# A change to a kernel

A Trainium2 kernel in Tile for eight cores. Each change is traced through the code before it is run; then its result is given, and at the end why.

## The reference

~~~python
import numpy as np
import jax
import jax.numpy as jnp
def _softmax(x, axis=-1):
    return jax.nn.softmax(x, axis=axis)
def _gelu(x):
    return jax.nn.gelu(x, approximate=True)
def _silu(x):
    return jax.nn.silu(x)
def _sigmoid(x):
    return jax.nn.sigmoid(x)
def _layernorm(x, axis=-1, eps=1e-05):
    m = jnp.mean(x, axis=axis, keepdims=True)
    v = jnp.var(x, axis=axis, keepdims=True)
    return (x - m) / jnp.sqrt(v + eps)
def _scatter_add(tgt, idx, src, axis=0):
    return tgt.at[idx].add(src)
def _segment_sum(src, seg, n):
    return jax.ops.segment_sum(src, seg, n)
kernel_name = 'mk_adj_preln_d2_adj_r2_c40eba'
def setup_float32(seed: int=0):
    np.random.seed(seed)
    _w = jnp.asarray
    def _rec_inputs():
        import jax
        import jax.numpy as jnp
        _gk = jax.random.key(0)
        x = -0.0002037 + 1 * jax.random.normal(jax.random.fold_in(_gk, 1), (5000, 128), jnp.float32)
        _a = jax.random.bernoulli(jax.random.fold_in(_gk, 2), 0.0032, (5000, 5000))
        _af = _a.astype(jnp.float32)
        adj = _af
        return (x, adj)
    x, adj = _rec_inputs()
    def _L0_gnn_setup():
        import jax, jax.numpy as jnp
        import numpy as np
        N = 5000
        F = 128
        C = 16
        AL = 0.1
        EPS = 1e-12
        key = jax.random.key(0)
        k1, k2, k3, k4 = jax.random.split(key, 4)
        A = (jax.random.uniform(k1, (N, N)) > 0.99).astype(jnp.float32)
        x = jax.random.normal(k2, (N, F), dtype=jnp.float32)
        h0 = jax.random.normal(k3, (N, F), dtype=jnp.float32)
        labels = jax.random.randint(k4, (N,), 0, C)
        y = jax.nn.one_hot(labels, C, dtype=jnp.float32)
        return {'input': x, 'A': A, 'h0': h0, 'y': y}
    _L0_gnn_all = _L0_gnn_setup()
    _L0_gnn_in = {k: v for k, v in _L0_gnn_all.items() if k in ('h0', 'y')}
    del _L0_gnn_all
    def _L1_gnn_setup():
        import jax, jax.numpy as jnp
        import numpy as np
        N = 4096
        D = 128
        ALPHA = 0.2
        NEG_INF = -9000000000000000.0
        key = jax.random.key(0)
        k1, k2, k3, k4, k5, k6 = jax.random.split(key, 6)
        inputs = jax.random.normal(k1, (N, D), dtype=jnp.float32)
        adj = (jax.random.uniform(k2, (N, N)) < 32.0 / N).astype(jnp.float32)
        adj = jnp.maximum(adj, jnp.eye(N, dtype=jnp.float32))
        cmt_weight = jax.random.uniform(k3, (N, 1), dtype=jnp.float32)
        W = jax.random.normal(k4, (D, D), dtype=jnp.float32) * (1.0 / np.sqrt(D))
        a1 = jax.random.normal(k5, (D, 1), dtype=jnp.float32) * 0.1
        a2 = jax.random.normal(k6, (D, 1), dtype=jnp.float32) * 0.1
        return {'inputs': inputs, 'adj': adj, 'cmt_weight': cmt_weight, 'W': W, 'a1': a1, 'a2': a2}
    _L1_gnn_all = _L1_gnn_setup()
    _L1_gnn_in = {k: v for k, v in _L1_gnn_all.items() if k in ('cmt_weight', 'W', 'a1', 'a2')}
    del _L1_gnn_all
    return {'x': x, 'adj': adj, 'L0_gnn_h0': _L0_gnn_in['h0'], 'L0_gnn_y': _L0_gnn_in['y'], 'L1_gnn_cmt_weight': _L1_gnn_in['cmt_weight'], 'L1_gnn_W': _L1_gnn_in['W'], 'L1_gnn_a1': _L1_gnn_in['a1'], 'L1_gnn_a2': _L1_gnn_in['a2']}
def reference_float32(x, adj, L0_gnn_h0, L0_gnn_y, L1_gnn_cmt_weight, L1_gnn_W, L1_gnn_a1, L1_gnn_a2):
    import jax
    import jax.numpy as jnp
    def _L0_gnn_ref(input, A, h0, y):
        import jax, jax.numpy as jnp
        import numpy as np
        N = 5000
        F = 128
        C = 16
        AL = 0.1
        EPS = 1e-12
        adj = A * (y @ y.T)
        row_l1 = jnp.maximum(jnp.sum(jnp.abs(adj), axis=1, keepdims=True), EPS)
        adj = adj / row_l1
        support = adj @ input
        return (1.0 - AL) * support + AL * h0
    def _L1_gnn_ref(inputs, adj, cmt_weight, W, a1, a2):
        import jax, jax.numpy as jnp
        import numpy as np
        N = 4096
        D = 128
        ALPHA = 0.2
        NEG_INF = -9000000000000000.0
        Wh = inputs @ W
        f1 = Wh @ a1
        f2 = Wh @ a2
        e = jax.nn.leaky_relu(f1 + f2.T, negative_slope=ALPHA)
        scores = jnp.where(adj > 0, e, NEG_INF)
        att = jax.nn.softmax(scores, axis=-1)
        node_out = jax.nn.relu(att @ Wh)
        return node_out
    h = jnp.maximum(_layernorm(x, axis=-1), 0.0)
    x = x + _L0_gnn_ref(h, adj, L0_gnn_h0, L0_gnn_y)
    h = jnp.maximum(_layernorm(x, axis=-1), 0.0)
    x = x + _L1_gnn_ref(h, adj, L1_gnn_cmt_weight, L1_gnn_W, L1_gnn_a1, L1_gnn_a2)
    return x
_drawn_inputs = setup_float32
def setup_float32(seed=0):
    import zlib
    import numpy as np
    out = dict(_drawn_inputs(seed))
    spreads = {}
    factors = {'L1_gnn_a1': 3.676}
    for name, (base, spread) in spreads.items():
        noise = np.random.default_rng([zlib.crc32(name.encode()), seed]).standard_normal(out[name].shape)
        drawn = base * np.exp(spread * noise) if base else spread * noise
        out[name] = jnp.asarray(drawn.astype(out[name].dtype))
    for name, factor in factors.items():
        out[name] = (out[name] * factor).astype(out[name].dtype)
    return out
def setup_inputs():
    return {k: jnp.asarray(v).astype(jnp.bfloat16) for k, v in setup_float32(0).items()}
def reference(**inputs):
    out = reference_float32(**{k: v.astype(jnp.float32) for k, v in inputs.items()})
    return jax.tree.map(lambda v: v.astype(jnp.bfloat16), out)
~~~

## The kernel

This version passes the check below.

~~~python
import math
from contextlib import ExitStack
import concourse.bass as bass
from concourse import mybir
from concourse.masks import make_identity
AF = mybir.ActivationFunctionType
ALU = mybir.AluOpType
AX = mybir.AxisListType
BF = mybir.dt.bfloat16
F32 = mybir.dt.float32
U16 = mybir.dt.uint16
ET = mybir.EngineType
N, D, C = 5000, 128, 16
NT, NB, P = 40, 5, 128
NR = 8
TAIL = N - P
DUP = NT * P - N
PW = 136
HW_ = PW // 2
F0 = 40.0
RMAX = math.exp(0.8 * F0)
EPS = 1e-5
TINY = 1e-30
RW = 64
E1 = 3
def input_shard_spec():
    return {}
def kernel(tc, ins, outs):
    nc = tc.nc
    V, S, G, T = nc.vector, nc.scalar, nc.gpsimd, nc.tensor
    x, adj, h0, y = ins["x"], ins["adj"], ins["L0_gnn_h0"], ins["L0_gnn_y"]
    W, a1, a2 = ins["L1_gnn_W"], ins["L1_gnn_a1"], ins["L1_gnn_a2"]
    out = outs[0]
    pid = nc.partition_id()
    base4 = nc.s_assert_within(pid * 640 + 4 * P - (pid // 7) * DUP, 0, TAIL,
                               skip_runtime_bounds_check_because="4480 + 512 - 120 is the largest value, at pid 7")
    def row0(b):
        return pid * 640 + b * P if b < 4 else base4
    with (
        tc.sbuf_pool(name="cst", bufs=1) as cst,
        tc.sbuf_pool(name="big", bufs=1) as big,
        tc.sbuf_pool(name="sml", bufs=2) as sml,
        tc.tile_pool(name="drm", bufs=1, space=bass.MemoryType.DRAM) as drm,
        tc.psum_pool(name="pst", bufs=1) as pst,
        ExitStack() as late,
        ExitStack() as early,
    ):
        xs = big.tile([P, NB, D], BF, name="xs")
        hown = cst.tile([P, NB, D], BF, name="hown")
        at = big.tile([P, NB, NT, P], BF, name="at")
        ph1 = early.enter_context(tc.sbuf_pool(name="ph1", bufs=1))
        h = ph1.tile([P, NT, D], BF, name="h")
        attn = cst.tile([P, NB, P], BF, name="attn")
        yt = cst.tile([P, NT, 32], BF, name="yt")
        wn = cst.tile([P, D], BF, name="wn")
        av = cst.tile([P, 2], BF, name="av")
        h0s = cst.tile([P, NB, D], BF, name="h0s")
        V.memset(yt[:], 0.0)
        nc.sync.dma_start(out=xs[:, 0:4, :], in_=x[bass.ds(row0(0), 4 * P), :].rearrange("(b p) f -> p b f", p=P))
        nc.sync.dma_start(out=xs[:, 4, :], in_=x[bass.ds(row0(4), P), :])
        nc.scalar.dma_start(out=yt[:, 0:NT - 1, 0:C], in_=y[0:(NT - 1) * P, :].rearrange("(t p) c -> p t c", p=P))
        nc.scalar.dma_start(out=yt[:, NT - 1, 0:C], in_=y[TAIL:N, :])
        G.dma_start(out=wn[:], in_=W[:, :])
        G.dma_start(out=av[:, 0:1], in_=a2[:, :])
        G.dma_start(out=av[:, 1:2], in_=a1[:, :])
        S.preload_act_table_set("natural_log_exp_and_others")
        def load_at(b, lo, hi):
            nc.sync.dma_start_transpose(out=at[:, b, lo:hi, :], in_=adj[bass.ds(row0(b), P), lo * P:hi * P])
        load_at(0, 0, NT - 1)
        nc.sync.dma_start(out=attn[:, 0:4, :], in_=adj[bass.ds(row0(0), 4 * P), TAIL:N].rearrange("(b p) f -> p b f", p=P))
        nc.sync.dma_start(out=attn[:, 4, :], in_=adj[bass.ds(row0(4), P), TAIL:N])
        nc.sync.dma_start(out=h0s[:, 0:4, :], in_=h0[bass.ds(row0(0), 4 * P), :].rearrange("(b p) f -> p b f", p=P))
        nc.sync.dma_start(out=h0s[:, 4, :], in_=h0[bass.ds(row0(4), P), :])
        ident = cst.tile([P, P], BF, name="ident")
        make_identity(nc, ident[:])
        tn = cst.tile([P, P], BF, name="tn")
        V.memset(tn[:], TINY * N / P)
        onesb = cst.tile([P, P], BF, name="onesb")
        V.memset(onesb[:], 1.0)
        epst = cst.tile([P, 1], F32, name="epst")
        V.memset(epst[:], EPS)
        negone = cst.tile([P, 1], F32, name="negone")
        V.memset(negone[:], -1.0)
        val = cst.tile([P, NT], BF, name="val")
        V.memset(val[:], 1.0)
        V.memset(val[0:DUP, NT - 1:NT], 0.0)
        vlast = cst.tile([P, RW], BF, name="vlast")
        V.memset(vlast[:], 1.0)
        V.memset(vlast[0:DUP, :], 0.0)
        vown = cst.tile([P, NB], F32, name="vown")
        V.tensor_copy(out=vown[:], in_=val[:, bass.ds(pid * NB, NB)])
        y4 = cst.tile([P, 10, P], BF, name="y4")
        own4 = cst.tile([P, NB, P], BF, name="own4")
        wcat = cst.tile([P, D + 2], BF, name="wcat")
        xh = cst.tile([P, NB, D], F32, name="xh")
        x1 = cst.tile([P, NB, D], F32, name="x1")
        x1p = cst.tile([P, NB, D], F32, name="x1p")
        x1d = drm.tile([NB * P, D], F32, name="x1d")
        payf = [cst.tile([P, n, HW_], F32, name=f"payf{k}") for k, n in enumerate((E1, NB - E1))]
        every = [big.tile([P, NR, n, HW_], F32, name=f"every{k}") for k, n in enumerate((E1, NB - E1))]
        for t in payf:
            G.memset(t[:], 0.0)
        rrow = cst.tile([P, NB, P], BF, name="rrow")
        fin = [cst.tile([P, n, D], BF, name=f"fin{k}") for k, n in enumerate((3, 2))]
        free = at[:].rearrange("p b t i -> p (b t i)")
        gath = [free[:, 0:3072].rearrange("p (r b f) -> p r b f", r=NR, f=D),
                free[:, 3072:5120].rearrange("p (r b f) -> p r b f", r=NR, f=D)]
        gv = free[:, 5120:11520].rearrange("p (k n) -> p k n", n=NB * P)
        xwv = free[:, 11520:23040].rearrange("p (k n) -> p k n", n=NB * P)
        rlv = free[:, 23040:25600].rearrange("p (k n) -> p k n", n=NB * P)
        mk = big.tile([P, NT, NB, P], BF, name="mk")
        with tc.psum_pool(name="psA", bufs=1) as psA, tc.psum_pool(name="psS", bufs=1) as psS:
            def y_prep():
                for q0, q1 in ((0, 8), (8, 10)):
                    tp = psA.tile([P, 8, P], BF, name="acc", bufs=2)
                    for q in range(q0, q1):
                        T.transpose(tp[:, q - q0, :], yt[:, 4 * q:4 * q + 4, :].rearrange("p a c -> p (a c)"), ident[:])
                    S.activation(out=y4[:, q0:q1, :], in_=tp[:, 0:q1 - q0, :], func=AF.Copy)
                yown = cst.tile([P, NB, 4, 32], BF, name="yown")
                V.tensor_copy(out=yown[:], in_=yt[:, bass.ds(pid * NB, NB), None, :].to_broadcast([P, NB, 4, 32]))
                tp = psA.tile([P, 8, P], BF, name="acc", bufs=2)
                for b in range(NB):
                    T.transpose(tp[:, b, :], yown[:, b, :, :].rearrange("p a c -> p (a c)"), ident[:])
                S.activation(out=own4[:], in_=tp[:, 0:NB, :], func=AF.Copy)
            def w_prep():
                tp = psA.tile([P, 8, P], BF, name="acc", bufs=2)
                T.transpose(tp[:, 0, :], wn[:], ident[:])
                wt = cst.tile([P, P], BF, name="wt")
                V.tensor_copy(out=wt[:], in_=tp[:, 0, :])
                tpf = psA.tile([P, 2], F32, name="acc", bufs=2)
                T.matmul(tpf[:], lhsT=wt[:], rhs=av[:], start=True, stop=True)
                V.tensor_copy(out=wcat[:, 0:D], in_=wn[:])
                V.tensor_copy(out=wcat[:, D:D + 2], in_=tpf[:])
            def tail_prep():
                tp = psA.tile([P, 8, P], BF, name="acc", bufs=2)
                for b in range(NB):
                    T.transpose(tp[:, b, :], attn[:, b, :], ident[:])
                V.tensor_copy(out=at[:, :, NT - 1, :], in_=tp[:, 0:NB, :])
            def warm(n):
                wm = psA.tile([P, D], F32, name="acc", bufs=2)
                for _ in range(n):
                    T.matmul(wm[:], lhsT=ident[:], rhs=onesb[:], start=True, stop=True)
            def ln_own():
                st = sml.tile([P, NB, 6], F32, name="st")
                for t in range(NB):
                    V.bn_stats(out=st[:, t, :], in_=xs[:, t, :])
                mv = sml.tile([P, 4, NB], F32, name="mv")
                s, d, m2, _ = (mv[:, k, :] for k in range(4))
                V.tensor_tensor(out=d, in0=st[:, :, 1], in1=st[:, :, 4], op=ALU.subtract)
                V.tensor_tensor(out=m2, in0=st[:, :, 2], in1=st[:, :, 5], op=ALU.add)
                V.tensor_tensor(out=s, in0=st[:, :, 1], in1=st[:, :, 4], op=ALU.add)
                V.tensor_tensor(out=d, in0=d, in1=d, op=ALU.mult)
                V.scalar_tensor_tensor(out=m2, in0=d, scalar=32.0, in1=m2, op0=ALU.mult, op1=ALU.add)
                rs = sml.tile([P, NB], F32, name="rs")
                S.activation(out=rs[:], in_=m2, func=AF.Ln, scale=1.0 / D, bias=epst[:])
                S.activation(out=rs[:], in_=rs[:], func=AF.Exp, scale=-0.5)
                V.tensor_tensor(out=rs[:], in0=rs[:], in1=vown[:], op=ALU.mult)
                nmr = sml.tile([P, NB], F32, name="nmr")
                V.scalar_tensor_tensor(out=nmr[:], in0=s, scalar=-0.5, in1=rs[:], op0=ALU.mult, op1=ALU.mult)
                for t in range(NB):
                    if t < 3:
                        V.tensor_scalar(out=hown[:, t, :], in0=xs[:, t, :], scalar1=rs[:, t:t + 1],
                                        scalar2=nmr[:, t:t + 1], op0=ALU.mult, op1=ALU.add)
                    else:
                        S.activation(out=hown[:, t, :], in_=xs[:, t, :], func=AF.Relu,
                                     scale=rs[:, t:t + 1], bias=nmr[:, t:t + 1])
                V.tensor_scalar(out=hown[:, 0:3, :], in0=hown[:, 0:3, :], scalar1=0.0, scalar2=None, op0=ALU.max)
            LAG = 4
            THIRDS = ((0, 3, 7), (3, 6, 19), (6, 10, 34))
            tiles = {}
            ct = pst.tile([P, 3, 136], F32, name="ct")
            rsums = psA.tile([P, 8, RW], F32, name="rsums")
            def scores(b, t, mid=lambda: None):
                q0, q1, _ = THIRDS[t]
                ss = ph1.tile([P, 16, P], BF, name="ss", bufs=LAG + 2)
                ab = ph1.tile([P, 16, P], BF, name="ab", bufs=LAG)
                tiles[b, t] = ss, ab
                sp = [psS.tile([P, 4, P], F32, name=f"sp{g}") for g in range(4)]
                def half(gs):
                    for q in range(q0, q1):
                        for g in gs:
                            T.matmul(sp[g][:, q - q0, :], lhsT=y4[32 * g:32 * g + 32, q, :],
                                     rhs=own4[32 * g:32 * g + 32, b, :], start=True, stop=True,
                                     tile_position=(32 * g, 0))
                    for g in gs:
                        S.activation(out=ss[:, g:4 * (q1 - q0):4, :], in_=sp[g][:, 0:q1 - q0, :], func=AF.Copy)
                half((0, 1))
                mid()
                half((2, 3))
            def mult(b, t):
                q0, q1, p0 = THIRDS[t]
                ss, ab = tiles[b, t]
                n, k = 4 * (q1 - q0), p0 - 4 * q0
                G.tensor_tensor(out=ss[:, k:n, :], in0=ss[:, k:n, :], in1=at[:, b, p0:4 * q1, :], op=ALU.mult)
                V.tensor_tensor(out=ss[:, 0:k, :], in0=ss[:, 0:k, :], in1=at[:, b, 4 * q0:p0, :], op=ALU.mult)
            def absol(b, t, part):
                q0, q1, p0 = THIRDS[t]
                ss, ab = tiles[b, t]
                n, k = 4 * (q1 - q0), p0 - 4 * q0
                lo, hi = ((0, k), (k, n))[part]
                V.tensor_scalar(out=ab[:, lo:hi, :].bitcast(U16), in0=ss[:, lo:hi, :].bitcast(U16),
                                scalar1=0x7FFF, scalar2=None, op0=ALU.bitwise_and)
            def prod(b, t):
                q0, q1, _ = THIRDS[t]
                ss, ab = tiles[b, t]
                if t == 0:
                    tiles[b] = psA.tile([P, D], F32, name="acc", bufs=2), rsums[:, b, :]
                for j in range(4 * q0, 4 * q1):
                    T.matmul(tiles[b][0][:], lhsT=ss[:, j - 4 * q0, :], rhs=h[:, j, :], start=(j == 0), stop=(j == NT - 1))
            def rowsum(b, t):
                q0, q1, _ = THIRDS[t]
                ss, ab = tiles[b, t]
                for j in range(4 * q0, 4 * q1):
                    T.matmul(tiles[b][1], lhsT=ab[:, j - 4 * q0, :], rhs=vlast[:] if j == NT - 1 else onesb[:, 0:RW], start=(j == 0), stop=(j == NT - 1))
            def chain(b):
                acc, rsum = tiles[b]
                ri = sml.tile([P, 1], F32, name="ri")
                st = sml.tile([P, 6], F32, name="st2")
                mv = sml.tile([P, 2], F32, name="mv2")
                rs = sml.tile([P, 1], F32, name="rs2")
                rs8 = sml.tile([P, 2], F32, name="rs8")
                rsv = sml.tile([P, 1], F32, name="rsv")
                rsb = sml.tile([P, 1], BF, name="rsb")
                z = sml.tile([P, D], BF, name="z")
                zt = sml.tile([P, P], BF, name="zt")
                r = sml.tile([P, 1], F32, name="r")
                dd = sml.tile([P, 1], F32, name="dd")
                dg = sml.tile([P, P], BF, name="dg")
                pk, bb = (0, b) if b < E1 else (1, b - E1)
                pay = payf[pk][:].bitcast(BF)
                pf = payf[pk][:, bb, D // 2 + 1:D // 2 + 4]
                cb = ct[:, b % 3, :]
                wp = cb[:, 0:D + 2]
                def s0():
                    V.tensor_scalar(out=ri[:], in0=rsum[:, 0:1], scalar1=1e-12, scalar2=1.0 / 0.9, op0=ALU.max, op1=ALU.mult)
                def s1():
                    V.reciprocal(out=ri[:], in_=ri[:])
                def s2():
                    V.scalar_tensor_tensor(out=x1[:, b, :], in0=acc[:], scalar=ri[:], in1=xh[:, b, :],
                                           op0=ALU.mult, op1=ALU.add)
                    nc.sync.dma_start(out=x1d[b * P:(b + 1) * P, :], in_=x1[:, b, :])
                def s3():
                    V.bn_stats(out=st[:], in_=x1[:, b, :])
                def s4():
                    V.bn_aggr(out=mv[:], in_=st[:])
                def s4a():
                    S.activation(out=rs[:], in_=mv[:, 1:2], func=AF.Ln, bias=epst[:])
                    S.activation(out=rs[:], in_=rs[:], func=AF.Exp, scale=-0.5)
                def s5():
                    V.tensor_scalar(out=z[:], in0=x1[:, b, :], scalar1=mv[:, 0:1], scalar2=0.0, op0=ALU.subtract, op1=ALU.max)
                def s5a():
                    V.tensor_scalar(out=rs8[:, 0:1], in0=rs[:], scalar1=0.8, scalar2=None, op0=ALU.mult)
                    V.tensor_scalar(out=rs8[:, 1:2], in0=rs[:], scalar1=0.2, scalar2=None, op0=ALU.mult)
                    V.tensor_tensor(out=rsv[:], in0=rs[:], in1=vown[:, b:b + 1], op=ALU.mult)
                    V.tensor_tensor(out=rsb[:], in0=rs[:], in1=vown[:, b:b + 1], op=ALU.mult)
                def s6():
                    T.transpose(cb.bitcast(BF)[:, 0:P], z[:], ident[:])
                def s6a():
                    V.tensor_copy(out=zt[:], in_=cb.bitcast(BF)[:, 0:P])
                def s7():
                    T.matmul(wp, lhsT=zt[:], rhs=wcat[:], start=True, stop=True)
                    T.matmul(cb[:, D + 2:D + 3], lhsT=z[:], rhs=rsb[:], start=True, stop=True)
                def s7b():
                    S.activation(out=dd[:], in_=wp[:, D:D + 1], func=AF.Exp, scale=rs8[:, 1:2])
                    S.activation(out=r[:], in_=wp[:, D + 1:D + 2], func=AF.Exp, scale=rs8[:, 0:1])
                    S.activation(out=pf[:, 1:2], in_=wp[:, D:D + 1], func=AF.Exp, scale=rs8[:, 0:1])
                def s7a():
                    V.tensor_scalar(out=pay[:, bb, 0:D], in0=wp[:, 0:D], scalar1=rsv[:], scalar2=dd[:], op0=ALU.mult, op1=ALU.mult)
                    V.tensor_scalar(out=pay[:, bb, D:D + 1], in0=dd[:], scalar1=vown[:, b:b + 1], scalar2=None, op0=ALU.mult)
                    V.tensor_scalar(out=pf[:, 0:1], in0=wp[:, D:D + 1], scalar1=rs[:], scalar2=None, op0=ALU.mult)
                    V.tensor_copy(out=pf[:, 2:3], in_=cb[:, D + 2:D + 3])
                def s8():
                    V.tensor_scalar(out=r[:], in0=r[:], scalar1=RMAX, scalar2=None, op0=ALU.min)
                    V.tensor_scalar(out=dg[:], in0=ident[:], scalar1=r[:], scalar2=None, op0=ALU.mult)
                def s9():
                    T.matmul(cb[:, 0:P], lhsT=onesb[:], rhs=dg[:], start=True, stop=True)
                def s9a():
                    S.activation(out=rrow[:, b, :], in_=cb[:, 0:P], func=AF.Copy)
                return {(1, "v"): s0, (1, "a"): s1, (1, "b"): s2, (1, "c"): s3, (2, "v"): s4, (2, "a"): s5,
                        (3, "m"): s4a, (3, "q"): s6, (3, "c"): s5a, (4, "v"): s6a, (5, "m"): s7, (5, "e"): s7b,
                        (6, "v"): s7a, (6, "a"): s8, (7, "q"): s9, (8, "m"): s9a}
            live = []
            def slot(i, name):
                for i0, c in live:
                    if (i - i0, name) in c:
                        c[i - i0, name]()
            def mask(b, t):
                lo, hi = 4 * THIRDS[t][0], 4 * THIRDS[t][1]
                V.tensor_scalar(out=mk[:, lo:hi, b, :], in0=at[:, b, lo:hi, :], scalar1=0.0, scalar2=None, op0=ALU.is_gt)
            def gprep(b, eng):
                eng.tensor_tensor(out=gv[:, 0:NR, b * P:(b + 1) * P], in0=mk[:, 4::NB, b, :],
                                  in1=rrow[:, b, None, :].to_broadcast([P, NR, P]), op=ALU.mult)
                eng.tensor_tensor(out=gv[:, NR:NR + 2, b * P:(b + 1) * P], in0=mk[:, 3 * NB + 2::4 * NB, b, :],
                                  in1=rrow[:, b, None, :].to_broadcast([P, 2, P]), op=ALU.mult)
            with tc.manual_schedule(engines={ET.PE, ET.Activation, ET.DVE, ET.Pool}):
                ln_own()
                y_prep()
                w_prep()
                with tc.collective(replica_groups=[list(range(8))], shared_outs=[h[:]], sems=1) as ch:
                    ch.remote_dma_broadcast_einops(h[:].rearrange("p (r b) f -> p r b f", r=NR), hown[:],
                                                   remote_sem=ch.sems[0], repeat="R p b f -> S p R b f")
                    ch.wait_inc(ch.sems[0], 16, acquire=[h[:]])
                for b in range(1, NB):
                    cuts = (0, NT - 1) if b < NB - 1 else (0, 24, NT - 1)
                    for lo, hi in zip(cuts, cuts[1:]):
                        load_at(b, lo, hi)
                order = [(b, t) for b in range(NB) for t in range(3)]
                def send(k):
                    cc.remote_dma_broadcast_einops(every[k][:], payf[k][:], remote_sem=cc.sems[k], repeat="R p b f -> S p R b f")
                last = len(order)
                made = 0
                for i in range(last + LAG + 9):
                    lag = LAG if i < 8 else 3 if i < 11 else 2
                    done = []
                    while made < min(i - lag + 1, last):
                        done.append(order[made])
                        made += 1
                    def mid():
                        slot(i, "m")
                        for d in done:
                            prod(*d)
                    if i < last:
                        scores(*order[i], mid=mid)
                    else:
                        mid()
                    for d in done:
                        rowsum(*d)
                    if i == 2:
                        tail_prep()
                    if i == 3:
                        V.scalar_tensor_tensor(out=xh[:], in0=h0s[:], scalar=0.1, in1=xs[:], op0=ALU.mult, op1=ALU.add)
                    slot(i, "p")
                    slot(i, "v")
                    slot(i, "e")
                    if i < last:
                        mult(*order[i])
                    slot(i, "a")
                    if i < last:
                        absol(*order[i], 0)
                    slot(i, "b")
                    if 1 <= i < last + 1:
                        absol(*order[i - 1], 1)
                        mask(*order[i - 1])
                    slot(i, "c")
                    live += [(i, chain(b)) for b, t in done if t == 2]
                    slot(i, "q")
                    if i == last:
                        cc = late.enter_context(tc.collective(
                            replica_groups=[list(range(8))], shared_outs=[t[:] for t in every] + gath, sems=4))
                    if i == 17:
                        send(0)
                    if i == 16:
                        gprep(0, G)
                    if i == 17:
                        gprep(1, G)
                    if i == 20:
                        gprep(2, G)
                    if i == 22:
                        send(1)
                    if i == 23:
                        gprep(3, V)
                gprep(4, V)
            nc.sync.dma_start(out=x1p[:], in_=x1d[:].rearrange("(p b) f -> p b f", b=NB))
        with tc.psum_pool(name="ps2", bufs=1, reuse_waits="tile") as ps2:
            for k in range(2):
                cc.wait_inc(cc.sems[k], 16, acquire=[every[k][:]])
            accs = ps2.tile([P, NB, 512], F32, name="accs")
            started = set()
            def gather_rows(w, r, k, t):
                for b in range(NB):
                    T.matmul(accs[:, b, 0:D + 1], lhsT=w[:, b::NB], rhs=every[k][:].bitcast(BF)[:, r, t, 0:D + 1],
                             start=(b not in started), stop=False)
                    started.add(b)
            rr = rrow[:].rearrange("p b i -> p (b i)")
            nx = nr = 0
            for k, n in enumerate((E1, NB - E1)):
                for r in range(NR):
                    for t in range(n):
                        jt = r * NB + k * E1 + t
                        mj = mk[:, jt, :, :].rearrange("p b i -> p (b i)")
                        e = every[k][:, r, t, D // 2 + 2:D // 2 + 3]
                        if k * E1 + t == 4 or (k * E1 + t == 2 and r in (3, 7)):
                            g = gv[:, r if k else NR + r // 4, :]
                            w = rlv[:, nr % 4, :]
                            nr += 1
                            S.activation(out=w, in_=g, func=AF.Relu, scale=e, bias=negone[:])
                            gather_rows(mj, r, k, t)
                        else:
                            w = xwv[:, nx % 18, :]
                            nx += 1
                            V.tensor_scalar(out=w, in0=rr, scalar1=e, scalar2=1.0, op0=ALU.mult, op1=ALU.max)
                            eng = G if k * E1 + t == 1 or (k and r in (1, 4, 6)) else V
                            eng.tensor_tensor(out=w, in0=w, in1=mj, op=ALU.mult)
                        gather_rows(w, r, k, t)
            ut = cst.tile([P, 2], F32, name="ut")
            for k in range(2):
                V.tensor_reduce(out=ut[:, k:k + 1], in_=every[k][:, :, :, D // 2 + 3], axis=AX.XY, op=ALU.add)
            V.tensor_tensor(out=ut[:, 0:1], in0=ut[:, 0:1], in1=ut[:, 1:2], op=ALU.add)
            utb = cst.tile([P, P], BF, name="utb")
            V.tensor_scalar(out=utb[:], in0=onesb[:], scalar1=ut[:, 0:1], scalar2=TINY, op0=ALU.mult, op1=ALU.mult)
            for b in range(NB):
                T.matmul(accs[:, b, 0:D], lhsT=utb[:], rhs=wn[:], start=False, stop=False)
                T.matmul(accs[:, b, D:D + 1], lhsT=tn[:], rhs=onesb[:, 0:1], start=False, stop=True)
            rd = cst.tile([P, NB], F32, name="rd")
            for k, (b0, b1) in enumerate(((0, 3), (3, 5))):
                V.reciprocal(out=rd[:, b0:b1], in_=accs[:, b0:b1, D])
                nu = sml.tile([P, 3, D], F32, name="nu")
                for b in range(b0, b1):
                    S.activation(out=nu[:, b - b0, :], in_=accs[:, b, 0:D], func=AF.Relu, scale=rd[:, b:b + 1])
                V.tensor_tensor(out=fin[k][:], in0=nu[:, 0:b1 - b0, :], in1=x1p[:, b0:b1, :], op=ALU.add)
                cc.remote_dma_broadcast_einops(gath[k], fin[k][:], remote_sem=cc.sems[2 + k], repeat="R p b f -> S p R b f")
            for k, (b0, b1) in enumerate(((0, 3), (3, 5))):
                cc.wait_inc(cc.sems[2 + k], 16, acquire=[gath[k]])
                nb = b1 - b0
                eng = (nc.sync, nc.scalar)[k]
                eng.dma_start(out=out[0:7 * 640, :].rearrange("(r p b) f -> p r b f", r=7, b=NB)[:, :, b0:b1, :],
                              in_=gath[k][:, 0:7, :, :])
                eng.dma_start(out=out[4480:4990, :].rearrange("(p b) f -> p b f", b=NB)[:, b0:b1, :],
                              in_=gath[k][0:102, 7, :, :])
                if k == 0:
                    eng.dma_start(out=out[4990:4992, :][None], in_=gath[k][102:103, 7, 0:2, :])
                    eng.dma_start(out=out[4992:4993, :][None], in_=gath[k][126:127, 7, 2:3, :])
                else:
                    eng.dma_start(out=out[4993:4995, :][None], in_=gath[k][126:127, 7, 0:2, :])
                eng.dma_start(out=out[4995:5000, :][None][:, b0:b1, :], in_=gath[k][127:128, 7, :, :])
~~~

## The check

Each version is built for the chip and then run in the instruction-level simulator with its race detector on. The run must end, and the outputs must be finite and agree with the reference within bounds. A version can fail by a data race, a semaphore race, a deadlock, NaN or inf, wrong values, a read of memory that it has not written, or a refusal by the build. The simulator fills memory that was never written with NaN and refuses most reads of bytes that still belong to an earlier tile. Tile gives a tile its slot at its first write; tiles of one tag take their slots in the order in which the code first writes them, while other ready work may be reordered; a deadlock over slots is found when the kernel is built.

## Change 1, to the kernel above

~~~diff
--- before.py
+++ after.py
@@ -106,8 +106,8 @@
         gath = [free[:, 0:3072].rearrange("p (r b f) -> p r b f", r=NR, f=D),
                 free[:, 3072:5120].rearrange("p (r b f) -> p r b f", r=NR, f=D)]
         gv = free[:, 5120:11520].rearrange("p (k n) -> p k n", n=NB * P)
-        xwv = free[:, 11520:23040].rearrange("p (k n) -> p k n", n=NB * P)
-        rlv = free[:, 23040:25600].rearrange("p (k n) -> p k n", n=NB * P)
+        xwv = free[:, 11520:19200].rearrange("p (k n) -> p k n", n=NB * P)
+        rlv = free[:, 19200:25600].rearrange("p (k n) -> p k n", n=NB * P)
         mk = big.tile([P, NT, NB, P], BF, name="mk")
         with tc.psum_pool(name="psA", bufs=1) as psA, tc.psum_pool(name="psS", bufs=1) as psS:
             def y_prep():
@@ -187,14 +187,17 @@
                 half((0, 1))
                 mid()
                 half((2, 3))
+            def share(b, t):
+                q0, q1, p0 = THIRDS[t]
+                return q0, q1, p0 + 3 * (b == NB - 1 and t == 2)
             def mult(b, t):
-                q0, q1, p0 = THIRDS[t]
+                q0, q1, p0 = share(b, t)
                 ss, ab = tiles[b, t]
                 n, k = 4 * (q1 - q0), p0 - 4 * q0
                 G.tensor_tensor(out=ss[:, k:n, :], in0=ss[:, k:n, :], in1=at[:, b, p0:4 * q1, :], op=ALU.mult)
                 V.tensor_tensor(out=ss[:, 0:k, :], in0=ss[:, 0:k, :], in1=at[:, b, 4 * q0:p0, :], op=ALU.mult)
             def absol(b, t, part):
-                q0, q1, p0 = THIRDS[t]
+                q0, q1, p0 = share(b, t)
                 ss, ab = tiles[b, t]
                 n, k = 4 * (q1 - q0), p0 - 4 * q0
                 lo, hi = ((0, k), (k, n))[part]
@@ -229,8 +232,12 @@
                 pk, bb = (0, b) if b < E1 else (1, b - E1)
                 pay = payf[pk][:].bitcast(BF)
                 pf = payf[pk][:, bb, D // 2 + 1:D // 2 + 4]
-                cb = ct[:, b % 3, :]
-                wp = cb[:, 0:D + 2]
+                held = {}
+                def bank():
+                    if not held:
+                        cb = ct[:, b, :] if b < 3 else psS.tile([P, 512], F32, name=f"sp{b - 3}")
+                        held.update(cb=cb, wp=cb[:, 0:D + 2])
+                    return held["cb"], held["wp"]
                 def s0():
                     V.tensor_scalar(out=ri[:], in0=rsum[:, 0:1], scalar1=1e-12, scalar2=1.0 / 0.9, op0=ALU.max, op1=ALU.mult)
                 def s1():
@@ -254,17 +261,22 @@
                     V.tensor_tensor(out=rsv[:], in0=rs[:], in1=vown[:, b:b + 1], op=ALU.mult)
                     V.tensor_tensor(out=rsb[:], in0=rs[:], in1=vown[:, b:b + 1], op=ALU.mult)
                 def s6():
-                    T.transpose(cb.bitcast(BF)[:, 0:P], z[:], ident[:])
+                    cb, wp = bank()
+                    T.transpose(cb[:, 0:P // 2].bitcast(BF), z[:], ident[:])
                 def s6a():
-                    V.tensor_copy(out=zt[:], in_=cb.bitcast(BF)[:, 0:P])
+                    cb, wp = bank()
+                    V.tensor_copy(out=zt[:], in_=cb[:, 0:P // 2].bitcast(BF))
                 def s7():
+                    cb, wp = bank()
                     T.matmul(wp, lhsT=zt[:], rhs=wcat[:], start=True, stop=True)
                     T.matmul(cb[:, D + 2:D + 3], lhsT=z[:], rhs=rsb[:], start=True, stop=True)
                 def s7b():
+                    cb, wp = bank()
                     S.activation(out=dd[:], in_=wp[:, D:D + 1], func=AF.Exp, scale=rs8[:, 1:2])
                     S.activation(out=r[:], in_=wp[:, D + 1:D + 2], func=AF.Exp, scale=rs8[:, 0:1])
                     S.activation(out=pf[:, 1:2], in_=wp[:, D:D + 1], func=AF.Exp, scale=rs8[:, 0:1])
                 def s7a():
+                    cb, wp = bank()
                     V.tensor_scalar(out=pay[:, bb, 0:D], in0=wp[:, 0:D], scalar1=rsv[:], scalar2=dd[:], op0=ALU.mult, op1=ALU.mult)
                     V.tensor_scalar(out=pay[:, bb, D:D + 1], in0=dd[:], scalar1=vown[:, b:b + 1], scalar2=None, op0=ALU.mult)
                     V.tensor_scalar(out=pf[:, 0:1], in0=wp[:, D:D + 1], scalar1=rs[:], scalar2=None, op0=ALU.mult)
@@ -273,8 +285,10 @@
                     V.tensor_scalar(out=r[:], in0=r[:], scalar1=RMAX, scalar2=None, op0=ALU.min)
                     V.tensor_scalar(out=dg[:], in0=ident[:], scalar1=r[:], scalar2=None, op0=ALU.mult)
                 def s9():
+                    cb, wp = bank()
                     T.matmul(cb[:, 0:P], lhsT=onesb[:], rhs=dg[:], start=True, stop=True)
                 def s9a():
+                    cb, wp = bank()
                     S.activation(out=rrow[:, b, :], in_=cb[:, 0:P], func=AF.Copy)
                 return {(1, "v"): s0, (1, "a"): s1, (1, "b"): s2, (1, "c"): s3, (2, "v"): s4, (2, "a"): s5,
                         (3, "m"): s4a, (3, "q"): s6, (3, "c"): s5a, (4, "v"): s6a, (5, "m"): s7, (5, "e"): s7b,
@@ -340,7 +354,8 @@
                     slot(i, "b")
                     if 1 <= i < last + 1:
                         absol(*order[i - 1], 1)
-                        mask(*order[i - 1])
+                        if i < last - 1:
+                            mask(*order[i - 1])
                     slot(i, "c")
                     live += [(i, chain(b)) for b, t in done if t == 2]
                     slot(i, "q")
@@ -357,6 +372,9 @@
                         gprep(2, G)
                     if i == 22:
                         send(1)
+                    if i == 21:
+                        mask(*order[last - 2])
+                        mask(*order[last - 1])
                     if i == 23:
                         gprep(3, V)
                 gprep(4, V)
@@ -381,12 +399,12 @@
                         e = every[k][:, r, t, D // 2 + 2:D // 2 + 3]
                         if k * E1 + t == 4 or (k * E1 + t == 2 and r in (3, 7)):
                             g = gv[:, r if k else NR + r // 4, :]
-                            w = rlv[:, nr % 4, :]
+                            w = rlv[:, nr, :]
                             nr += 1
                             S.activation(out=w, in_=g, func=AF.Relu, scale=e, bias=negone[:])
                             gather_rows(mj, r, k, t)
                         else:
-                            w = xwv[:, nx % 18, :]
+                            w = xwv[:, nx % 12, :]
                             nx += 1
                             V.tensor_scalar(out=w, in0=rr, scalar1=e, scalar2=1.0, op0=ALU.mult, op1=ALU.max)
                             eng = G if k * E1 + t == 1 or (k and r in (1, 4, 6)) else V
~~~

### Trace

1. Hunks in the diff's order.
 - `xwv` becomes `free[:, 11520:19200]` and `rlv` becomes `free[:, 19200:25600]`, both views of `at`.
 - `share(b, t)` is new. `mult` and `absol` take their split from it (`ss`, `ab`, `at`).
 - `cb` and `wp` become a lazy `bank()`: `ct` for b below 3, else a `psS` tile with tag `sp0` or `sp1`.
 - `s6` to `s9a`, apart from `s8`, call `bank()`, and the transpose view becomes `cb[:, 0:P // 2].bitcast(BF)`.
 - The in-loop `mask` runs only for `i < last - 1`; two masks move to `i == 21`.
 - `rlv` is indexed by `nr`, and `xwv` by `nx % 12`.

2. Do the views and indices fit? `at` has 5*40*128 = 25600 elements per partition. `xwv` holds 7680/640 = 12 rows and `rlv` 6400/640 = 10 rows. `nr` rises for k=0, t=2 with r in (3, 7), which is 2 times, and for k=1, t=1 with all 8 r. That makes 10 uses, indices 0 to 9. `nx` counts 30 and wraps at 12, so use 12 rewrites row 0. Tile records the PE reads of row 0 from `gather_rows(w, r, k, t)` as earlier accesses of the same `at` bytes, so the rewrite waits for them. No index leaves its view.

3. Which blocks of `at` do the views now cover? Block b occupies 5120*b to 5120*(b+1). `gath` covers block 0, `gv` block 1 and 1280 elements of block 2, `xwv` the rest of block 2 and block 3 up to 19200, and `rlv` the end of block 3 and all of block 4. Block 4 is what the delayed masks read, which makes their order against `rlv` the question for step 6.

4. Does the split agree everywhere? For (4, 2), q0=6, q1=10 and p0=34+3=37, so n=16 and k=13. Pool multiplies `ss[:, 13:16]` by `at[:, 4, 37:40]`, and Vector `ss[:, 0:13]` by `at[:, 4, 24:37]`. The shapes match and the two ranges are disjoint. `absol` part 0 covers 0:13 at i=14, and part 1 covers 13:16 at i=15. `rowsum(4, 2)` comes at i=16, so all of `ab` is written before it. Other pairs, such as (0, 0) with p0=7, are unchanged. The operands are all SBUF, legal for Pool.

5. When does each chain run? With lag 4, then 3 from i=8, then 2 from i=11, `made` reaches 3 at i=6, 6 at i=8, 10 at i=11, 12 at i=13 and 15 at i=16. The chains for b=0 to 4 therefore start at i0 = 6, 8, 11, 13, 16. The first `bank()` call is in `s6` at i0+3: i=16 for b=3 and i=19 for b=4. The last use is `s9a` at i0+8: i=21 and i=24. The loop runs i=0 to 27, so both fall inside the `psS` context.

6. Are the delayed masks complete and in time? In the loop, i=1 to 13 mask `order[0]` to `order[12]`; i=14 and 15 skip; i=21 masks `order[13]` and `order[14]`, which are (4, 1) and (4, 2). Every part of `mk` is written once.
 - `gprep(3, V)` at i=23 reads b=3, masked by i=12. `gprep(4, V)` follows the loop, after i=21 on Vector. The phase-two `mj` reads come later still.
 - `rlv` and `xwv` writes come later in the trace than the masks that read the same `at` bytes. They are ordinary accesses of one tile, so Tile orders the ACT write after the Vector read.
 - Could a remote write reach block 4 while the masks still read it? `cc` opens at i=15 with `gath` as a shared output, and `gath` ends at element 5120. The delayed masks start at 20480+12*128 = 22016. Peers cannot write there.

7. Can the `sp0` and `sp1` tiles deadlock or overlap a score tile? The last `scores` call is at i=14. Its `sp0` and `sp1` tiles are read by the `S.activation` calls of `half((0, 1))`, and nothing reads them later. The chain's first write to tag `sp0` is at i=16, after that in the code's order, and PE waits for the ACT reads, which need only matmuls already issued. No score tile of the tag follows. Chain 4 takes `sp1`, a different slot, so neither chain waits for the other. No cycle arises.

8. Are sizes, dtypes and accumulation sound in the new banks? `[P, 512]` F32 is 2048 bytes, equal to `[P, 4, P]` F32, so the tag keeps one bank. The transpose writes 64 words viewed as 128 BF elements, unit step and even length, starting at a word boundary. The Trainium skill's PSUM page says each such element lands at its own address. `s6a` reads exactly those 128 elements. `s7` writes columns 0:130 and then 130:131, both with `start=True` and no later accumulation, so clearing the bank's bits harms nothing. `s9` overwrites 0:128 after `s7b` and `s7a` have read. Each read is of written columns. For b below 3 the address in `ct` is as before, since `b % 3` equals b.

9. Is there a bank conflict? Chain 3 in `sp0` and chain 4 in `sp1` have separate banks, and `ct` keeps its own. PE, ACT and Vector touch one chain's tile in turn, and Tile tracks these dependencies and serializes two engines on a bank within a tensor. Then `accs` may reuse the closed pools' banks: with `reuse_waits="tile"` its first write has to wait for the former tiles, chain tiles included. The `gather_rows` operands also need `rrow`, whose last part is written by `s9a` of chain 4, the last reader of `sp1`. For `sp0` the last ACT read is at i=21, earlier on the same strict-FIFO queue. The Vector reads `s7a` (i=19 and 22) precede `s8`, which feeds `s9`. So the order holds by data too.

10. Do the sends still carry complete data? Chain 2's `s7a` is at i=17 slot "v", before `send(0)` at the end of i=17. Chain 4's `s7a` is at i=22, before `send(1)`. Chain 3's is at i=19. The masks at i=21 only delay Vector. Semaphores and their counts are untouched.

11. The riskiest new access is the chain's write to the reused `sp0`/`sp1` slots, closed by the last `scores` at i=14 against the first `s6` at i=16. Next is the late mask read of block 4, closed by its place ahead of the `rlv` writes and by `gath` ending at 5120. No fault was met on any schedule; the forecast is a pass.

Verdict before the run: it passes the check (chance of passing: 88 in 100).

### Result

The version passed the check.

## Why change 1 passed

A near version gave wrong values:

~~~text
AssertionError: relative error 1.783952e+00 > 2e-2
assert 1.7839521250497612 < 0.02
~~~

From that version to this one:

~~~diff
--- before.py
+++ after.py
@@ -169,5 +169,5 @@
             THIRDS = ((0, 3, 7), (3, 6, 19), (6, 10, 34))
             tiles = {}
-            ct = pst.tile([P, 512], F32, name="ct")
+            ct = pst.tile([P, 3, 136], F32, name="ct")
             rsums = psA.tile([P, 8, RW], F32, name="rsums")
             def scores(b, t, mid=lambda: None):
@@ -236,5 +236,5 @@
                 def bank():
                     if not held:
-                        cb = ct if b < 3 else psS.tile([P, 512], F32, name=f"sp{b - 3}")
+                        cb = ct[:, b, :] if b < 3 else psS.tile([P, 512], F32, name=f"sp{b - 3}")
                         held.update(cb=cb, wp=cb[:, 0:D + 2])
                     return held["cb"], held["wp"]
~~~

Chains 0 and 1 overlap in time, with the writes of one between the writes and reads of the other, so they need separate PSUM columns. Chains 0, 1 and 2 start at i = 6, 8 and 11. `ct[:, b, :]` gives each 136 columns, 3 * 544 = 1632 bytes, within one 2 KiB bank. The PSUM page's bank-wide bit clearing costs nothing here, because each write into `ct` has `start=True` or is a transpose and nothing accumulates.

In the near version `cb = ct if b < 3` puts all three chains on the same columns. Chain 0's `s7` writes `wp` at i=11 in slot "m". Chain 1's `s6` transposes into words 0 to 63 in slot "q" of the same trip. Chain 0's `s7a` reads `wp[:, 0:D]` only at i=12, so half of those columns hold chain 1's bits. Next, chain 0's `s9` at i=13 overwrites columns 0 to 127 before chain 1's `s7a` reads them at i=14. These accesses are ordered as written, which fits a message of wrong values (relative error 1.783952) rather than a race. The code's order decides: keeping the accesses in order does not preserve a value that a later write replaces. Chains 3 and 4 hold `sp0` and `sp1`, written first after the last `scores` at i=14.

On a chip. No chip run of this version is shown, and a pass in the simulator leaves that open.

The trace in hindsight. The forecast was right. Step 8 decided it for the columns that the near version lost: "the address in `ct` is as before, since `b % 3` equals b" keeps chains 0 to 2 on separate slices. It did not walk the overlap of their lifetimes, though step 5's starts of 6, 8, 11, 13 and 16 are correct and supply it. Steps 7 and 9 close the reused score banks, and step 6 closes the late masks. Recounted: 12 and 10 rows, 10 and 30 uses, mask start 22016, sends at 17 and 22. The result settles, for the simulator, the doubts over `sp0`, `sp1` and block 4 of `at`.

To carry over. When software-pipelined chains get new PSUM scratch, lay out each chain's first write and last read by trip and slot, and check that chains alive together have different columns, since ordering alone does not keep an overwritten value.
